# A change to a kernel

A Trainium2 kernel in raw Bass. Each change is traced through the code before it is run; then its result is given, and at the end why.

## The inputs

The reference program's inputs, by name, type and shape:

~~~text
x: float32 [4, 256, 256]
ctx_2048: float32 [4, 256, 256]
L0_ffn_router_weight: float32 [16, 256]
L0_ffn_router_bias: float32 [16]
L0_ffn_gate_up_proj: float32 [16, 256, 512]
L0_ffn_gate_up_proj_bias: float32 [16, 512]
L0_ffn_down_proj: float32 [16, 256, 256]
L0_ffn_down_proj_bias: float32 [16, 256]
~~~

## The kernel

This version passes the check below. Parts that the changes do not touch are left out, as marked.

~~~python
# ... lines 1 to 3 stand in the diff
F32 = mybir.dt.float32
F32R = mybir.dt.float32r
BF16 = mybir.dt.bfloat16
U32 = mybir.dt.uint32
ALU = mybir.AluOpType
ACT = mybir.ActivationFunctionType
AX = mybir.AxisListType
P = 128
NEG = -1.0e30
# ... lines 13 to 15 left out
TOP_K = 4
def xattn_moe(nc, x, ctx_in, w_router, b_router, w_gu, b_gu, w_dn, b_dn, score_dram, out):
    B, S, D = x.shape
    E = w_router.shape[0]
    H = 16
    HD = D // H
    PAIRS = H // 2
    T = B * S
    NT = T // P
    TB = S // P
    KD = D // P
    F = w_dn.shape[1]
    FD = F // P
    SC = 1.0 / HD ** 0.5
    ST = 64
    GRP = 512
    NG = T // GRP
    CH = NG * FD
    UNITS = 6
    ST_RING, P_RING = 4, 12
    assert (B, TB, KD, FD, NG) == (4, 2, 2, 2, 2)
    with ExitStack() as es:
        def sb(name, shape, dt=F32):
            return es.enter_context(nc.sbuf_tensor(name, shape, dt))
# ... lines 40 to 51 stand in the diff
        mv = sb("mv", [P, NT, 2])
        var_eps = sb("var_eps", [P, 2, NT])
        rstd = sb("rstd", [P, 2, NT])
        shift = sb("shift", [P, 2, NT])
# ... lines 56 to 58 left out
        q_t = sb("q_t", [P, 2, PAIRS, S], F32R)
        k_t = sb("k_t", [P, 2, PAIRS, 2, S], F32R)
        v_aug = sb("v_aug", [P, 2, TB, H, 32])
        neg_max = sb("neg_max", [P, 2, TB, 2, PAIRS])
        max_t = sb("max_t", [H, 2, S], F32R)
        prob = sb("prob", [P, P_RING, 512])
        o_t = sb("o_t", [P, 4, S])
# ... lines 66 to 79 left out
        lg2 = sb("lg2", [P, NT, 2 * E])
        logits = sb("logits", [P, NT, E])
        top8 = sb("top8", [P, NT, 8])
        idx8 = sb("idx8", [P, NT, 8], U32)
        idx_f = sb("idx_f", [P, NT, TOP_K])
        top_d = sb("top_d", [P, NT, TOP_K])
        top_e = sb("top_e", [P, NT, TOP_K])
# ... lines 87 to 92 left out
        score_sT = sb("score_sT", [P, T], F32R)
        score_t = sb("score_t", [64 + E, T])
        score_b = q_stack[:, 0, :, :, :].bitcast(F32).rearrange("p t h c -> p t (h c)")
# ... lines 96 to 108 left out
        x_in = [sem(f"x_in{b}") for b in range(B)]
        ctx_dma = [sem(f"ctx_in{b}") for b in range(B)]
# ... lines 111 to 113 left out
        consts = sem("consts")
# ... lines 115 to 134 left out
        pv_done = sem("pv_done")
        o_evac = sem("o_evac")
        y_ready = sem("y_ready")
        topd_ready = sem("topd_ready")
        tope_ready = sem("tope_ready")
        score_ready = sem("score_ready")
        score_t_ready = sem("score_t_ready")
        score_out = sem("score_out")
# ... lines 143 to 148 stand in the diff
        gu_done = sem("gu_done")
        g_ready = sem("g_ready")
        u_ready = sem("u_ready")
# ... lines 152 to 162 left out
        def fwait(eng, s, n):
            if not isinstance(n, int) or n > 0:
                eng.wait_ge(s, n)
        def slot(b):
            def of(kind, batch, numbers):
                return [(kind, batch, n) for n in numbers]
            old = b - 1
            if b + 1 < B:
                new = b + 1
                order = [("T", new, (0, 1, 2)), ("V", old, (4,)), ("T", new, (3,)), ("S", b, (0,)), ("V", old, (5,)),
                         ("T", new, (4, 5)), ("V", old, (6,)), ("T", new, (6,)), ("S", b, (1,)), ("V", old, (7,)),
                         ("T", new, (7,)), ("X", new, (0, 1)), ("O", old, (0,)), ("X", new, (2,)), ("O", old, (1,)),
                         ("S", b, (2,)), ("X", new, (3, 4)), ("V", b, (0,)), ("X", new, (5, 6)), ("S", b, (3,)),
                         ("V", b, (1,)), ("X", new, (7, 8, 9)), ("S", b, (4,)), ("V", b, (2,)), ("X", new, (10, 11)),
                         ("S", b, (5,)), ("V", b, (3,)), ("M", new, (0,))]
            else:
                order = [("V", old, (4, 5)), ("S", b, (0,)), ("Y", 0, (0,)), ("Y", 1, (0,)), ("V", old, (6,)),
                         ("L", 0, (0,)), ("V", old, (7,)), ("S", b, (1,)), ("O", old, (0, 1)), ("S", b, (2,)),
                         ("V", b, (0, 1)), ("S", b, (3,)), ("V", b, (2, 3)), ("R", 0, (0,)), ("S", b, (4, 5)),
                         ("Y", 2, (0,)), ("V", b, (4, 5, 6, 7)), ("O", b, (0, 1))]
            return [u for kind, batch, numbers in order if batch >= 0 for u in of(kind, batch, numbers)]
        steps = [("T", 0, n) for n in range(8)] + [("X", 0, n) for n in range(12)] + [("M", 0, 0)]
        for b in range(B):
            steps += slot(b)
        late = [("Y", B - 1, 0), ("L", 1, 0), ("R", 1, 0)]
        PARTS = [(0, NT // 2), (NT // 2, NT)]
        def t_use(n):
            return n // 4, (n // 2) % 2, n % 2
        def x_use(n):
# ... lines 192 to 194 left out
            return 1, n // 4, 2 * (n % 4), 2, S
# ... lines 196 to 199 left out
        uses = [u for u in steps + late if u[0] in "TXMOYLR"]
        slot_of = {u: i for i, u in enumerate(uses)}
        emptied = []
        n_act = n_dve = 0
        for kind, _, n in uses:
            if kind == "T" and t_use(n)[2] == 1:
                n_act += 2
                emptied.append((work_act, n_act))
# ... lines 208 to 217 stand in the diff
            def load_weights(e, par):
                sp.dma_start(raw_gu[:, par, :, :], w_gu[e].rearrange("(k p) n -> p k n", p=P)
                             ).then_inc(raw_in[par], 16)
                sp.dma_start(raw_dn[:, par, :, :], w_dn[e].rearrange("(k p) n -> p k n", p=P)
                             ).then_inc(raw_in[par], 16)
            def load_scores(e, par, tg):
                sp.dma_start(score_b[:, par, tg * GRP:(tg + 1) * GRP],
                             score_dram[e, tg * GRP:(tg + 1) * GRP].partition_broadcast(P)
                             ).then_inc(score_in[par][tg], 16)
            for b in range(B):
# ... lines 228 to 239 left out
            for b in range(B):
                sp.wait_ge(*emptied[slot_of[("M", b, 0)]])
# ... lines 242 to 245 left out
            for part in range(2):
                lo, hi = PARTS[part]
                sp.wait_ge(score_t_ready, part + 1)
# ... lines 249 to 256 stand in the diff
                    sp.wait_ge(w_hi, 2 * e + 2)
                    sp.wait_ge(w_lo, 3 * e + 3)
                    load_weights(e + 2, par)
                    for tg in range(NG):
                        sp.wait_ge(us_ready, CH * e + FD * (tg + 1))
                        load_scores(e + 2, par, tg)
# ... lines 263 to 268 left out
        def _(pool):
            done = [0]
            def step(ins):
                done[0] += 1
                ins.then_inc(pool_step, 1)
            def settle():
                pool.wait_ge(pool_step, done[0])
            step(pool.memset(ident[:, :], 0.0))
            settle()
# ... lines 278 to 283 stand in the diff
                pool.tensor_tensor(rstd[:, which, t], var_eps[:, which, t], neg_half[:, :], ALU.pow
                                   ).then_inc(rstd_ready, 1)
            def stack_pads(par):
                for t in range(TB):
                    pool.memset(q_stack[:, par, t, :, 32:48].bitcast(F32), 0.0).then_inc(consts, 1)
                    pool.memset(k_stack[:, par, t, :, 32:48].bitcast(F32), 0.0).then_inc(consts, 1)
                pool.wait_ge(consts, 1 + 6 * par + 4)
                for t in range(TB):
                    pool.memset(k_stack[:, par, t, :, 32:33].bitcast(F32), 1.0).then_inc(consts, 1)
            def dup(b):
# ... lines 294 to 297 left out
                pool.tensor_scalar(qs[:, :, 48:64], qs[:, :, 0:16].bitcast(F32), 1.0, 1.0, ALU.mult, ALU.mult
                                   ).then_inc(stack_dup, 1)
                pool.tensor_scalar(ks[:, :, 16:32], ks[:, :, 0:16].bitcast(F32), 1.0, 1.0, ALU.mult, ALU.mult
                                   ).then_inc(stack_dup, 1)
# ... lines 302 to 308 stand in the diff
                                       1.0, 1.0, ALU.mult, ALU.mult).then_inc(v_ready, 1)
            def select(u):
                pool.wait_ge(exp_done, u + 1)
                w, n = (S, 2) if u % UNITS < 4 else (P, 4)
# ... lines 313 to 318 stand in the diff
                                   raw_gu[:, par, k, :].rearrange("p (d g) -> p g d", g=2),
                                   gu_hi[:, par, k, :, :].bitcast(F32), ALU.subtract).then_inc(w_lo, 1)
            def lo_dn(e, par):
# ... lines 322 to 324 left out
            def key_pads(par, v):
                rows = slice(64 - 64 * v, 128 - 64 * v)
                pool.memset(k_t[rows, par, :, v, :].bitcast(F32), 0.0).then_inc(k_pads, 1)
            stack_pads(0)
            settle()
# ... lines 330 to 334 left out
            step(pool.memset(ident_b[:, :], 0.0))
            step(pool.memset(mask_diag[:, :, :], 0.0))
            settle()
            pool.affine_select(out=ident_b[:, :], in_=ident_b[:, :], compare_op=ALU.not_equal, fill=1.0, base=0,
                               pattern=[[-1, P]], channel_multiplier=1).then_inc(consts, 1)
            pool.affine_select(out=mask_diag[:, :, :], in_=mask_diag[:, :, :], compare_op=ALU.is_ge, fill=NEG,
                               base=0, pattern=[[0, 4], [-1, P]], channel_multiplier=1).then_inc(consts, 1)
            for b in range(1, B):
                rsqrt(b, 0)
            pool.memset(v_aug[:, :, :, :, HD:32].rearrange("p a t h c -> p (a t h) c"), 0.0).then_inc(v_pads, 1)
            pool.wait_ge(v_pads, 1)
            pool.memset(v_aug[:, :, :, :, HD:HD + 1].rearrange("p a t h c -> p (a t h) c"), 1.0
                        ).then_inc(v_pads, 1)
            values(0)
            for par in (1,):
                for t in range(TB):
                    pool.memset(q_stack[:, par, t, :, 32:48].bitcast(F32), 0.0).then_inc(consts, 1)
                    pool.memset(k_stack[:, par, t, :, 32:48].bitcast(F32), 0.0).then_inc(consts, 1)
                pool.wait_ge(consts, 13)
                for t in range(TB):
                    pool.memset(k_stack[:, par, t, :, 32:33].bitcast(F32), 1.0).then_inc(consts, 1)
            pool.wait_ge(consts, 15)
            for v in range(2):
                key_pads(1, v)
                pool.wait_ge(k_pads, v + 2)
# ... lines 360 to 365 stand in the diff
            for kind, b, n in steps:
                if kind == "S":
                    u = 2 * UNITS * b + 2 * n
                    select(u)
                    select(u + 1)
                    if n == 2:
                        if 2 <= b + 1 < B:
# ... lines 373 to 388 stand in the diff
                    fwait(pool, h_ready, n - 1)
                    pool.tensor_tensor(glu[:, c % 2, :], gate[:, c % 2, :], sig[:, c % 2, :],
                                       ALU.mult).then_inc(glu_ready, 1)
                    if not last and c < 2:
# ... lines 393 to 405 stand in the diff
                          ).then_inc(ctx_dma[0], 16)
            def stack_high(b):
                par = b % 2
                if b >= 2:
                    act.wait_ge(work_full, slot_of[("T", b - 2, 7)] + 1)
# ... lines 411 to 413 left out
                act.activation(ks[:, :, 0:16], ctx_tok[:, TB * b:TB * b + TB, :]
                               .rearrange("p t (h d) -> p (t h) d", h=H), ACT.Copy).then_inc(stack_hi, 1)
                act.wait_ge(q_norm_ready, TB * (b + 1))
                act.activation(qs[:, :, 0:16], q_norm[:, par, :, :]
                               .rearrange("p t (h d) -> p (t h) d", h=H), ACT.Copy).then_inc(stack_hi, 1)
            def keys_out(b, n):
                t, half, _ = t_use(n)
                u = ("T", b, n)
                act.wait_ge(work_full, slot_of[u] + 1)
                if b >= 2:
                    act.wait_ge(st_full, 2 * UNITS * (b - 1))
                src = ps[:, work_bank(u), :].rearrange("p (a q) -> p a q", a=4)
                for v in range(2):
                    rows = slice(64 * v, 64 * v + 64)
                    act.activation(k_t[rows, b % 2, 4 * half:4 * half + 4, v, t * P:(t + 1) * P], src[rows],
                                   ACT.Copy).then_inc(work_act, 1)
# ... lines 430 to 452 stand in the diff
            def split_dn(e, par):
                act.activation(dn_hi[:, par, :, :], raw_dn[:, par, :, :], ACT.Copy).then_inc(w_hi, 1)
            stack_high(0)
            for kind, b, n in steps:
                if kind == "T" and t_use(n)[2] == 1:
                    keys_out(b, n)
                    if b == 0 and n == 7:
                        stack_high(1)
# ... lines 461 to 478 stand in the diff
                act.activation(h_hi[:, c, :], hid[:, c, :], ACT.Copy).then_inc(hhi_ready, 1)
# ... lines 480 to 494 stand in the diff
                        if not first:
                            act.wait_ge(gu_done, CH * e)
                        split_gu(e + 1, 1 - par)
                    if not last and c == 2:
                        if not first:
                            act.wait_ge(dn_done, CH * e)
                        split_dn(e + 1, 1 - par)
            expert(0, 0, True, False)
            expert(1, 1, False, False)
            with act.Fori(1, E // 2 - 1) as i:
                expert(2 * i, 0, False, False)
                expert(2 * i + 1, 1, False, False)
            expert(E - 2, 0, False, False)
            expert(E - 1, 1, False, True)
            high_half(CH * E - 1, CH - 1)
            for tg in range(NG):
                act.wait_ge(dn_done, CH * E - 2 * (NG - 1 - tg))
                act.activation(out_t[:, tg, 0, :], ps[:, acc_bank(tg, 0), :], ACT.Copy).then_inc(outt_ready[0], 1)
        @block.vector
        def _(dve):
            done = [0]
            def step(ins):
                done[0] += 1
                ins.then_inc(dve_step, 1)
            def settle():
                dve.wait_ge(dve_step, done[0])
            def row_stats(i):
                step(dve.bn_stats(stats[:, i, :], x_tok[:, i, :]))
            def variance(b, which):
                settle()
                for i in range(TB * b, TB * b + TB):
                    step(dve.bn_aggr(mv[:, i, :], stats[:, i, :]))
                settle()
                t = slice(TB * b, TB * b + TB)
                dve.tensor_scalar(var_eps[:, which, t], mv[:, t, 1], EPS, None, ALU.add).then_inc(var_ready, 1)
            def norm_shift(b, which):
                dve.wait_ge(rstd_ready, B * which + b + 1)
# ... lines 532 to 556 left out
            def queries_out(b, n):
                t, half, _ = t_use(n)
                u = ("T", b, n)
                dve.wait_ge(work_full, slot_of[u] + 1)
                if b >= 2:
                    dve.wait_ge(st_full, 2 * UNITS * (b - 1))
# ... lines 563 to 565 left out
            def row_max(b, n):
                t, s, p0, np_, keys = x_use(n)
                u = ("X", b, n)
                dve.wait_ge(work_full, slot_of[u] + 1)
                if b >= 2 and n == 0:
                    dve.wait_ge(work_full, slot_of[("M", b - 2, 0)] + 1)
                dve.tensor_reduce(neg_max[:, b % 2, t, s, p0:p0 + np_],
                                  ps[:, work_bank(u), :].rearrange("p (a k) -> p a k", k=keys),
                                  AX.X, ALU.max, negate=True).then_inc(work_dve, 1)
            def max_rows_t(b):
                u = ("M", b, 0)
                dve.wait_ge(work_full, slot_of[u] + 1)
                if b >= 2:
                    dve.wait_ge(max_rows[b % 2], 32 * (b // 2))
                dve.tensor_copy(max_t[:, b % 2, :], ps[0:H, work_bank(u), 0:S]).then_inc(work_dve, 1)
            def attn_out(b, t):
                u = ("O", b, t)
                i = TB * b + t
                dve.wait_ge(work_full, slot_of[u] + 1)
# ... lines 585 to 591 left out
                dve.wait_ge(*emptied[slot_of[u]])
# ... lines 593 to 616 left out
            def router(part):
                lo, hi = PARTS[part]
# ... lines 619 to 621 left out
                dve.wait_ge(work_full, slot_of[u] + 1)
                dve.tensor_copy(lg2[:, t, :], ps[:, work_bank(u), 0:m * 2 * E].rearrange("p (t c) -> p t c", t=m)
                                ).then_inc(work_dve, 1)
                dve.wait_ge(*emptied[slot_of[u]])
# ... lines 626 to 633 left out
                dve.tensor_tensor(top_d[:, t, :], top8[:, t, 0:TOP_K], top8[:, t, 0:1].to_broadcast([P, m, TOP_K]),
                                  ALU.subtract).then_inc(topd_ready, 1)
# ... lines 636 to 644 left out
                dve.wait_ge(tope_ready, part + 1)
# ... lines 646 to 667 left out
            def scores_out(part, n):
                u = ("R", part, n)
                tiles = range(*PARTS[part])
                cols = slice(tiles[0] * P, (tiles[-1] + 1) * P)
                w = len(tiles) * P
                dve.wait_ge(work_full, slot_of[u] + 1)
                dve.tensor_copy(score_t[64:64 + E, cols], ps[64:64 + E, work_bank(u), 0:w]).then_inc(score_t_ready, 1)
                dve.tensor_copy(score_sT[:, cols], ps[:, work_bank(u), 0:w]).then_inc(work_dve, 1)
# ... lines 676 to 689 left out
            for kind, b, n in steps:
# ... lines 691 to 696 left out
                elif kind == "M":
                    max_rows_t(b)
                    if b == 0:
# ... lines 700 to 703 left out
                        step(dve.tensor_copy(bdn_tmp[:, :], bdn_raw[:, :]))
                        step(dve.tensor_copy(bdn_st[0:2 * E, :], bdn_raw[0:2 * E, :]))
                        settle()
                        step(dve.tensor_tensor(bdn_st[2 * E:3 * E, :], bdn_raw[2 * E:3 * E, :],
                                               bdn_tmp[2 * E:3 * E, :].bitcast(F32), ALU.subtract))
                elif kind == "O":
# ... lines 710 to 712 left out
                elif kind == "S":
                    if n == 2 and b + 2 < B:
                        queries(b + 2)
                    if n == 4 and b + 2 < B:
# ... lines 717 to 719 left out
                elif kind == "Y":
                    tokens_low(b)
                elif kind == "L":
                    router(b)
                elif kind == "R":
                    scores_out(b, n)
            tokens(B - 1)
            def low_half(n, c):
                dve.wait_ge(hhi_ready, n + 1)
                fwait(dve, dn_done, n - 3)
                dve.tensor_tensor(h_lo[:, c, :], hid[:, c, :], h_hi[:, c, :].bitcast(F32), ALU.subtract
                                  ).then_inc(hlo_ready, 1)
            def hidden(n, c):
                dve.wait_ge(glu_ready, n + 1)
                dve.wait_ge(us_ready, n + 1)
# ... lines 735 to 741 stand in the diff
                    b0 = 2 * (c % 2)
                    dve.wait_ge(gu_done, n + 1)
                    fwait(dve, glu_ready, n - 1)
                    dve.tensor_scalar(gate[:, c % 2, :], ps[:, b0, :], bias_g[:, f, bass.ds(e, 1)], LIMIT,
                                      ALU.add, ALU.min).then_inc(g_ready, 1)
# ... lines 747 to 758 stand in the diff
                    if not (first and c == 0):
# ... lines 760 to 773 stand in the diff
            for tg in range(NG):
                dve.wait_ge(dn_done, N - 2 * (NG - 1 - tg))
                dve.tensor_copy(out_t[:, tg, 1, :], ps[:, acc_bank(tg, 1), :]).then_inc(outt_ready[1], 1)
            for j in range(4):
                dve.wait_ge(out_tr, j + 1)
                dve.tensor_tensor(out_sb[:, 2 * j:2 * j + 2, :], ps[:, j, :].rearrange("p (t d) -> p t d", t=2),
                                  x_tok[:, 2 * j:2 * j + 2, :], ALU.add).then_inc(out_ready, 1)
        @block.tensor
# ... lines 782 to 789 stand in the diff
                    pe.wait_ge(consts, (7, 15)[b % 2])
                    pe.wait_ge(stack_lo, 2 * b + 2)
                    pe.wait_ge(stack_dup, 2 * b + 2)
                t, half, which = t_use(n)
                bank = claim(("T", b, n))
                src = (q_stack, k_stack)[which]
                for j in range(4):
                    pair = 4 * half + j
                    tr = pe.transpose(ps[:, bank, j * P:(j + 1) * P],
# ... lines 799 to 801 left out
            def row_scores(b, n):
                t, s, p0, np_, keys = x_use(n)
                bank = claim(("X", b, n))
                if n in (0, 4):
                    for last in (4 * t + 2, 4 * t + 3):
                        pe.wait_ge(*emptied[slot_of[("T", b, last)]])
                if n == 0:
                    pe.wait_ge(k_pads0, 1)
                    pe.wait_ge(k_pads, 2 * min(b, 1) + 1)
                    pe.wait_ge(consts, 9)
                for j in range(np_):
                    pe.matmul(ps[:, bank, j * keys:(j + 1) * keys],
                              q_t[:, b % 2, p0 + j, t * P:(t + 1) * P],
                              k_t[:, b % 2, p0 + j, s, 0:keys], start=(j == 0), stop=True,
                              skip_group_check=True)
                diag = ps[:, bank, :].rearrange("p (a k) -> p a k", k=keys)[:, :, keys - P:keys]
                pe.matmul(diag, ident_b[:, :], mask_diag[:, 0:np_, :], start=False, stop=True,
                          skip_group_check=True).then_inc(work_full, 1)
            def maxima_t(b):
                bank = claim(("M", b, 0))
                pe.wait_ge(*emptied[slot_of[("X", b, 11)]])
                for t in range(TB):
                    tr = pe.transpose(ps[0:H, bank, t * P:(t + 1) * P],
                                      neg_max[:, b % 2, t, :, :].rearrange("p s a -> p (s a)"), ident[:, :])
                tr.then_inc(work_full, 1)
            def scores(b, n):
                if n == 0:
                    pe.wait_ge(max_rows[b % 2], 32 * (b // 2 + 1))
                u = 2 * UNITS * b + 2 * n
# ... lines 831 to 836 stand in the diff
                        pair = 4 * s2 + p0 + j
                        mm = pe.matmul(ps[:, (u + v) % ST_RING, j * w:(j + 1) * w],
                                       k_t[:, b % 2, pair, s, kt * P:(kt + 1) * P],
                                       q_t[:, b % 2, pair, q0:S], start=True, stop=True)
                    mm.then_inc(st_full, 1)
# ... lines 842 to 868 stand in the diff
            def tokens_t(b):
                bank = claim(("Y", b, 0))
                pe.wait_ge(y_ready, TB * (b + 1))
                for k in range(KD):
                    for t in range(TB):
                        tr = pe.transpose(ps[:, bank, (TB * k + t) * P:(TB * k + t + 1) * P],
                                          y[:, TB * b + t, k * P:(k + 1) * P], ident[:, :])
                tr.then_inc(work_full, 1)
            def router_logits(part):
                lo, hi = PARTS[part]
                bank = claim(("L", part, 0))
                pe.wait_ge(*emptied[slot_of[("Y", (hi - 1) // TB, 0)]])
                for i in range(lo, hi):
                    for k in range(KD):
                        for half in (y_hi, y_lo):
                            mm = pe.matmul(ps[:, bank, (i - lo) * 2 * E:(i - lo + 1) * 2 * E],
                                           half[:, k, i * P:(i + 1) * P], wr_t[:, k, :],
                                           start=(k == 0 and half is y_hi), stop=(k == KD - 1 and half is y_lo))
                mm.then_inc(work_full, 1)
            def scores_tr(part, n):
                bank = claim(("R", part, n))
                pe.wait_ge(score_ready, part + 1)
                for j, i in enumerate(range(*PARTS[part])):
                    tr = pe.transpose(ps[:, bank, j * P:(j + 1) * P], score_st[:, i, :].bitcast(F32), ident[:, :])
                tr.then_inc(work_full, 1)
            pe.wait_ge(consts, 1)
            pe.wait_ge(small_in, 96)
            for k in range(KD):
                pe.transpose(ps[:, 7, k * E:(k + 1) * E], wr_sb[:, k * P:(k + 1) * P], ident[0:E, 0:E])
            for g in range(2):
                for f in range(FD):
                    at = KD * E + (g * FD + f) * E
                    tr = pe.transpose(ps[:, 7, at:at + E], bgu_sb[:, 2 * f * P + g:2 * (f + 1) * P:2],
                                      ident[0:E, 0:E])
            tr.then_inc(small_t, 1)
            for kind, b, n in steps:
# ... lines 905 to 914 left out
                elif kind == "O":
                    output(b, n)
                elif kind == "Y":
                    tokens_t(b)
                elif kind == "L":
                    router_logits(b)
                elif kind == "R":
                    scores_tr(b, n)
            def gate_up(e, par, c):
                n = CH * e + c
                tg, f = c // FD, c % FD
                b0 = 2 * (c % 2)
                fwait(pe, u_ready, n - 1)
# ... lines 928 to 930 left out
                tok = slice(tg * GRP, (tg + 1) * GRP)
                for g in range(2):
                    for k in range(KD):
                        hi = gu_hi[:, par, k, g, f * P:(f + 1) * P]
                        lo = gu_lo[:, par, k, g, f * P:(f + 1) * P]
                        o = ps[:, b0 + g, :]
                        pe.matmul(o, hi, y_hi[:, k, tok], start=(k == 0), stop=False)
                        pe.matmul(o, hi, y_lo[:, k, tok], start=False, stop=False)
                        mm = pe.matmul(o, lo, y_hi[:, k, tok], start=False, stop=(k == KD - 1))
                mm.then_inc(gu_done, 1)
            def down(n, e, par, c):
                tg, f = c // FD, c % FD
                pe.wait_ge(hlo_ready, n + 1)
                pe.wait_ge(w_lo, 3 * e + 3)
                for m in range(KD):
                    hi = dn_hi[:, par, f, m * P:(m + 1) * P]
                    lo = dn_lo[:, par, f, m * P:(m + 1) * P]
                    o = ps[:, acc_bank(tg, m), :]
                    pe.matmul(o, hi, h_hi[:, c, :], start=False, stop=True, skip_group_check=True)
# ... lines 950 to 955 stand in the diff
                              score_sT[:, tg * GRP:(tg + 1) * GRP], start=True, stop=True, skip_group_check=True)
            def expert(e, par, first):
                for c in range(CH):
# ... lines 959 to 981 stand in the diff
            with pe.Fori(1, E // 2) as i:
                expert(2 * i, 0, False)
                expert(2 * i + 1, 1, False)
            down(CH * E - 2, E - 1, 1, 2)
            def outputs_back(j):
                tg = j // 2
                pe.wait_ge(u_ready, CH * E)
                pe.wait_ge(outt_ready[0], tg + 1)
                pe.wait_ge(outt_ready[1], tg + 1)
                for a in range(2):
                    for m in range(KD):
                        col = ((2 * j + a) % 4) * P
                        tr = pe.transpose(ps[:, j, (a * KD + m) * P:(a * KD + m + 1) * P],
                                          out_t[:, tg, m, col:col + P], ident[:, :])
# ... lines 996 to 1003 left out
def kernel(**inputs):
    import numpy as _np
    import concourse.bacc as _bacc
    from concourse import mybir as _mybir
    from concourse.bass_utils import run_bass_kernel_spmd as _run
    nc = _bacc.Bacc("TRN2", target_bir_lowering=False, num_devices=1)
    arrays, args = {}, []
    for name in _INS:
        a = _np.ascontiguousarray(inputs[name])
        arrays[f"in_{name}_dram"] = a
        args.append(nc.dram_tensor(f"in_{name}_dram", a.shape, _mybir.dt.from_np(a.dtype), kind="ExternalInput").ap())
    tokens = args[0].shape[0] * args[0].shape[1]
    scores = nc.dram_tensor("scores_dram", (args[2].shape[0], tokens), _mybir.dt.float32, kind="Internal").ap()
# ... lines 1017 to 1020 left out
~~~

## The check

Each version is built for the chip and then run in the instruction-level simulator with its race detector on. The run must end, and the outputs must be finite and agree with the reference within bounds. A version can fail by a data race, a semaphore race, a deadlock, NaN or inf, wrong values, a read of memory that it has not written, or a refusal by the build. The simulator fills memory that was never written with NaN and refuses most reads of bytes that still belong to an earlier tile. The race detector takes semaphore waits and drains, with what follows from them, as order. Queue order serves between TensorE's matmuls and transposes, except in the row-tile case below; on another engine it does not order a compute instruction's write after an earlier compute instruction's read, whatever the distance. It also counts as data races, when nothing orders them, two engines on one PSUM bank and 32-partition quadrant, reads included; two matmuls from different row tiles of one tiling mode into one bank and quadrant; and two Pool instructions in which different Q7 cores both read or both write the same 16 partitions, the cores being counted from each operand's start partition. A wait on an engine's compute instruction covers its earlier compute instructions. Most reads of SBUF or PSUM bytes last written under another tensor's name are refused, padding included.

## Change 1, to the kernel above

~~~diff
--- before.py
+++ after.py
@@ -1,3 +1,4 @@
+import math
 from contextlib import ExitStack
 import concourse.bass as bass
 from concourse import mybir
@@ -40,12 +41,15 @@
         def sem(name):
             return es.enter_context(nc.semaphore(name))
         ps = es.enter_context(nc.psum_tensor("ps", [P, 8, 512], F32))
-        WORK, PVB = 4, 6
+        SCORE, WORK, PVB = (0, 1, 2, 3), (4, 5, 6), 7
         ident = sb("ident", [P, P])
         ident_b = sb("ident_b", [P, P], BF16)
         mask_diag = sb("mask_diag", [P, 4, P], BF16)
         iota_e = sb("iota_e", [P, E])
         neg_half = sb("neg_half", [P, TB])
+        euler = sb("euler", [P, NT // 2, TOP_K])
+        sel_f = sb("sel_f", [P, 2, P])
+        sel = sb("sel", [P, 2, P], F32R)
         x_tok = sb("x_tok", [P, NT, D])
         ctx_tok = sb("ctx_tok", [P, NT, D])
         stats = sb("stats", [P, NT, 6])
@@ -143,6 +147,8 @@
         yhi_ready = sem("yhi_ready")
         ylo_ready = sem("ylo_ready")
         score_in = [[sem(f"score_in{p}{g}") for g in range(NG)] for p in range(2)]
+        sel_full = sem("sel_full")
+        score_sel = sem("score_sel")
         raw_in = [sem("raw_in0"), sem("raw_in1")]
         w_hi = sem("w_hi")
         w_lo = sem("w_lo")
@@ -208,10 +214,24 @@
             else:
                 n_dve += 1
                 emptied.append((work_dve, n_dve))
+        bank_of, before = [], []
+        last_use = {}
+        for i, (kind, b, _) in enumerate(uses):
+            free = WORK if i < len(uses) - len(late) else WORK[:2]
+            if b == 0 and kind in "TX":
+                free = WORK + SCORE
+            bank = min(free, key=lambda k: last_use.get(k, -1))
+            bank_of.append(bank)
+            before.append(last_use.get(bank))
+            last_use[bank] = i
+            if uses[i] == ("X", 0, 11):
+                first_batch = dict(last_use)
+            if i == len(uses) - len(late) - 1:
+                attention_last = dict(last_use)
         def work_bank(use):
-            return WORK + slot_of[use] % 2
+            return bank_of[slot_of[use]]
         def acc_bank(tg, m):
-            return (PVB, WORK)[tg] + m
+            return (6, 4)[tg] + m
         block = es.enter_context(nc.Block())
         @block.sync
         def _(sp):
@@ -249,8 +269,9 @@
                 sp.dma_start(score_dram[:, lo * P:hi * P], score_t[64:64 + E, lo * P:hi * P]
                              ).then_inc(score_out, 16)
                 sp.wait_ge(score_out, 16 * (part + 1))
-                for par in range(2):
-                    load_scores(par, par, part)
+                if part == 0:
+                    for par in range(2):
+                        load_scores(par, par, 0)
             with sp.Fori(0, E // 2 - 1) as i:
                 for par in range(2):
                     e = 2 * i + par
@@ -278,6 +299,7 @@
             pool.affine_select(out=ident[:, :], in_=ident[:, :], compare_op=ALU.not_equal, fill=1.0, base=0,
                                pattern=[[-1, P]], channel_multiplier=1).then_inc(consts, 1)
             step(pool.memset(neg_half[:, :], -0.5))
+            step(pool.memset(euler[:, :, :], math.e))
             def rsqrt(b, which):
                 pool.wait_ge(var_ready, B * which + b + 1)
                 t = slice(TB * b, TB * b + TB)
@@ -302,7 +324,7 @@
             def values(b):
                 pool.wait_ge(ctx_dma[b], 16)
                 if b >= 2:
-                    pool.wait_ge(pv_done, 4 * (b - 1))
+                    pool.wait_ge(pv_done, 2 * (b - 1))
                 for t in range(TB):
                     pool.tensor_scalar(v_aug[:, b % 2, t, :, 0:HD],
                                        ctx_tok[:, TB * b + t, :].rearrange("p (h d) -> p h d", h=H),
@@ -313,6 +335,11 @@
                 blk = prob[:, u % P_RING, :].rearrange("p (h q) -> p h q", q=w)[:, :, 0:P]
                 pool.affine_select(out=blk, in_=blk, compare_op=ALU.is_ge, fill=0.0, base=0,
                                    pattern=[[0, n], [1, P]], channel_multiplier=-1).then_inc(sel_done, 1)
+            def top_exp(part):
+                lo, hi = PARTS[part]
+                pool.wait_ge(topd_ready, part + 1)
+                pool.tensor_tensor(top_e[:, lo:hi, :], euler[:, :, :], top_d[:, lo:hi, :], ALU.pow
+                                   ).then_inc(tope_ready, 1)
             def lo_gu(e, par, k):
                 pool.wait_ge(w_hi, 2 * e + 1)
                 pool.tensor_tensor(gu_lo[:, par, k, :, :],
@@ -360,6 +387,13 @@
             dup(1)
             pool.iota(iota_e[:, :], pattern=[[1, E]], base=0, channel_multiplier=0,
                       allow_small_or_imprecise_dtypes=True).then_inc(consts, 1)
+            step(pool.memset(sel_f[:, :, :], 0.0))
+            for row in (0, E):
+                settle()
+                step(pool.affine_select(out=sel_f[:, :, :], in_=sel_f[:, :, :], compare_op=ALU.not_equal, fill=1.0,
+                                        base=-row, pattern=[[-1, 2], [0, P]], channel_multiplier=1))
+            settle()
+            pool.tensor_scalar(sel[:, :, :], sel_f[:, :, :], 1.0, 1.0, ALU.mult, ALU.mult).then_inc(consts, 1)
             values(1)
             pool.memset(bdn_st[:, :].bitcast(F32), 0.0).then_inc(small_pads, 1)
             pool.memset(score_st[:, :, :].bitcast(F32), 0.0).then_inc(small_pads, 1)
@@ -373,16 +407,16 @@
                             values(b + 1)
                         if b >= 1:
                             rsqrt(b - 1, 1)
-                    if n == 3 and b == 0:
-                        lo_gu(0, 0, 0)
-                    if n == 4 and b == 0:
-                        lo_gu(0, 0, 1)
+                    if n in (4, 5) and b == 1:
+                        lo_gu(0, 0, n - 4)
                     if n == 3 and b + 2 < B:
                         dup(b + 2)
-                    if n == 5 and b == 0:
+                    if n == 3 and b == 2:
                         lo_dn(0, 0)
+                    if n == 1 and b == B - 1:
+                        top_exp(0)
             rsqrt(B - 1, 1)
-            def expert(e, par, last):
+            def expert(e, par, first, last):
                 for c in range(CH):
                     n = CH * e + c
                     pool.wait_ge(sig_ready, n + 1)
@@ -393,13 +427,15 @@
                         lo_gu(e + 1, 1 - par, c)
                     if not last and c == 2:
                         lo_dn(e + 1, 1 - par)
-            expert(0, 0, False)
-            expert(1, 1, False)
+                    if first and c == 1:
+                        top_exp(1)
+            expert(0, 0, True, False)
+            expert(1, 1, False, False)
             with pool.Fori(1, E // 2 - 1) as i:
-                expert(2 * i, 0, False)
-                expert(2 * i + 1, 1, False)
-            expert(E - 2, 0, False)
-            expert(E - 1, 1, True)
+                expert(2 * i, 0, False, False)
+                expert(2 * i + 1, 1, False, False)
+            expert(E - 2, 0, False, False)
+            expert(E - 1, 1, False, True)
         @block.scalar
         def _(act):
             act.dma_start(ctx_tok[:, 0:TB, :], ctx_in[0].rearrange("(t p) d -> p t d", p=P)
@@ -430,23 +466,20 @@
             def exp_unit(u):
                 act.wait_ge(st_full, u + 1)
                 if u >= P_RING:
-                    act.wait_ge(pv_done, 2 * (u // UNITS - 1))
+                    act.wait_ge(pv_done, u // UNITS - 1)
                 act.activation(prob[:, u % P_RING, :], ps[:, u % ST_RING, :], ACT.Exp,
                                scale=SC).then_inc(exp_done, 1)
-            def output_t(b, g):
-                act.wait_ge(pv_done, 4 * b + g + 1)
+            def output_t(b, s2):
+                act.wait_ge(pv_done, 2 * b + s2 + 1)
                 if b >= 1:
                     act.wait_ge(work_full, slot_of[("O", b - 1, TB - 1)] + 1)
-                act.activation(o_t[:, g, :], ps[:, PVB + g % 2, 0:S], ACT.Copy).then_inc(o_evac, 1)
+                act.activation(o_t[:, 2 * s2:2 * s2 + 2, :], ps[:, PVB, :].rearrange("p (g q) -> p g q", g=2),
+                               ACT.Copy).then_inc(o_evac, 1)
             def tokens_high(b):
                 act.wait_ge(work_full, slot_of[("Y", b, 0)] + 1)
                 act.activation(y_hi[:, :, b * S:(b + 1) * S],
                                ps[:, work_bank(("Y", b, 0)), :].rearrange("p (k s) -> p k s", k=KD), ACT.Copy
                                ).then_inc(yhi_ready, 1)
-            def top_exp(part):
-                lo, hi = PARTS[part]
-                act.wait_ge(topd_ready, part + 1)
-                act.activation(top_e[:, lo:hi, :], top_d[:, lo:hi, :], ACT.Exp).then_inc(tope_ready, 1)
             def split_gu(e, par):
                 act.activation(gu_hi[:, par, :, :, :], raw_gu[:, par, :, :].rearrange("p k (d g) -> p k g d", g=2),
                                ACT.Copy).then_inc(w_hi, 1)
@@ -461,18 +494,17 @@
                 elif kind == "S":
                     exp_unit(2 * UNITS * b + 2 * n)
                     exp_unit(2 * UNITS * b + 2 * n + 1)
-                    if n == 1 and b == 0:
+                    if n == 3 and b == 1:
                         act.wait_ge(raw_in[0], 32)
                         split_gu(0, 0)
+                    if n == 4 and b == 1:
                         split_dn(0, 0)
                     if n == 3 and b + 2 < B:
                         stack_high(b + 2)
-                elif kind == "V" and n % 2:
-                    output_t(b, n // 2)
+                elif kind == "V" and n % 4 == 3:
+                    output_t(b, n // 4)
                 elif kind == "Y":
                     tokens_high(b)
-                if kind == "S" and b == B - 1 and n == 2:
-                    top_exp(0)
             def high_half(n, c):
                 act.wait_ge(h_ready, n + 1)
                 fwait(act, dn_done, n - 3)
@@ -480,15 +512,18 @@
             def expert(e, par, first, last):
                 for c in range(CH):
                     n = CH * e + c
-                    if first and c == 1:
-                        top_exp(1)
+                    if first and c == 3:
+                        for j in range(2):
+                            act.wait_ge(sel_full, j + 1)
+                            act.activation(score_b[:, j, GRP:T], ps[:, acc_bank(1, j), :], ACT.Copy
+                                           ).then_inc(score_sel, 1)
                     act.wait_ge(g_ready, n + 1)
                     fwait(act, glu_ready, n - 1)
                     act.activation(sig[:, c % 2, :], gate[:, c % 2, :], ACT.Sigmoid, scale=ALPHA
                                    ).then_inc(sig_ready, 1)
                     if first and c == 0:
                         tokens_high(B - 1)
-                    if not (first and c == 0):
+                    else:
                         high_half(n - 1, (c - 1) % CH)
                     if not last and c == 0:
                         act.wait_ge(raw_in[1 - par], 16 * (e + par) + 32)
@@ -735,7 +770,7 @@
                 fwait(dve, hlo_ready, n - 3)
                 dve.tensor_tensor(hid[:, c, :], up_s[:, c % 2, :], glu[:, c % 2, :], ALU.mult
                                   ).then_inc(h_ready, 1)
-            def expert(e, par, first):
+            def expert(e, par, first, second):
                 for c in range(CH):
                     n = CH * e + c
                     tg, f = c // FD, c % FD
@@ -747,12 +782,18 @@
                     fwait(dve, us_ready, n - 1)
                     dve.tensor_scalar(up[:, c % 2, :], ps[:, b0 + 1, :], bias_u[:, f, bass.ds(e, 1)],
                                       LIMIT + 1.0, ALU.add, ALU.min).then_inc(u_ready, 1)
+                    if first and c == 2:
+                        scores_out(1, 0)
                     if not (first and c == 0):
                         hidden(n - 1, (c - 1) % CH)
                     dve.wait_ge(u_ready, n + 1)
                     fwait(dve, h_ready, n - 1)
-                    if f == 0:
-                        dve.wait_ge(score_in[par][tg], 8 * (e - par) + 16)
+                    if f == 0 and tg == 0:
+                        dve.wait_ge(score_in[par][0], 8 * (e - par) + 16)
+                    elif f == 0 and second:
+                        dve.wait_ge(score_sel, e + 1)
+                    elif f == 0:
+                        dve.wait_ge(score_in[par][1], 8 * (e - par))
                     dve.scalar_tensor_tensor(up_s[:, c % 2, :], up[:, c % 2, :], 1.0 - LIMIT,
                                              score_b[:, par, tg * GRP:(tg + 1) * GRP], ALU.max, ALU.mult
                                              ).then_inc(us_ready, 1)
@@ -760,14 +801,13 @@
                         low_half(n - 1, (c - 1) % CH)
                     if first and c == 0:
                         tokens_low(B - 1)
+                    if first and c == 1:
                         router(1)
-                    if first and c == 1:
-                        scores_out(1, 0)
-            expert(0, 0, True)
-            expert(1, 1, False)
+            expert(0, 0, True, True)
+            expert(1, 1, False, True)
             with dve.Fori(1, E // 2) as i:
-                expert(2 * i, 0, False)
-                expert(2 * i + 1, 1, False)
+                expert(2 * i, 0, False, False)
+                expert(2 * i + 1, 1, False, False)
             N = CH * E
             hidden(N - 1, CH - 1)
             low_half(N - 1, CH - 1)
@@ -782,8 +822,8 @@
         def _(pe):
             def claim(use):
                 i = slot_of[use]
-                if i >= 2:
-                    pe.wait_ge(*emptied[i - 2])
+                if before[i] is not None:
+                    pe.wait_ge(*emptied[before[i]])
                 return work_bank(use)
             def stacks_t(b, n):
                 if n == 0:
@@ -831,6 +871,8 @@
                 s2, i = n // 3, 2 * (n % 3)
                 fwait(pe, exp_done, u + 2 - ST_RING)
                 for v in range(2):
+                    if u < ST_RING:
+                        pe.wait_ge(*emptied[first_batch[u + v]])
                     s, p0, np_, kt, q0 = st_unit(i + v)
                     w = S - q0
                     for j in range(np_):
@@ -842,27 +884,29 @@
             def weigh(b, n):
                 g, gg, s2 = n // 2, (n // 2) % 2, n // 4
                 sg = 2 * b + s2
+                col = (g % 2) * S
                 pe.wait_ge(sel_done, UNITS * (sg + 1))
                 pe.wait_ge(v_ready, TB * (b + 1))
                 if b == 0 and n == 0:
                     pe.wait_ge(v_pads, 2)
                     pe.wait_ge(small_done, 1)
-                if n % 2 == 0:
-                    fwait(pe, o_evac, 4 * b + g - 1)
+                if n % 4 == 0:
+                    fwait(pe, o_evac, sg)
                 for j in (0, 1) if n % 2 == 0 else (2, 3):
                     s, a = j % 2, j // 2
                     h = 4 * g + j
                     rows = slice(32 * j, 32 * j + 32)
                     p0 = prob[:, (sg * UNITS + 2 * gg + s) % P_RING, a * S:(a + 1) * S]
                     p1 = prob[:, (sg * UNITS + 4 + s) % P_RING, (2 * gg + a) * P:(2 * gg + a + 1) * P]
-                    pe.matmul(ps[rows, PVB + g % 2, 0:S], v_aug[:, b % 2, 0, h, :], p0, start=True, stop=True)
-                    mm = pe.matmul(ps[rows, PVB + g % 2, P:S], v_aug[:, b % 2, 1, h, :], p1,
+                    pe.matmul(ps[rows, PVB, col:col + S], v_aug[:, b % 2, 0, h, :], p0, start=True, stop=True,
+                              skip_group_check=True)
+                    mm = pe.matmul(ps[rows, PVB, col + P:col + S], v_aug[:, b % 2, 1, h, :], p1,
                                    start=False, stop=True, skip_group_check=True)
-                if n % 2:
+                if n % 4 == 3:
                     mm.then_inc(pv_done, 1)
             def output(b, t):
                 bank = claim(("O", b, t))
-                pe.wait_ge(o_evac, 4 * (b + 1))
+                pe.wait_ge(o_evac, 2 * (b + 1))
                 for g in range(4):
                     tr = pe.transpose(ps[:, bank, g * P:(g + 1) * P], o_t[:, g, t * P:(t + 1) * P], ident[:, :])
                 tr.then_inc(work_full, 1)
@@ -950,6 +994,11 @@
                     pe.matmul(o, hi, h_lo[:, c, :], start=False, stop=True, skip_group_check=True)
                     mm = pe.matmul(o, lo, h_hi[:, c, :], start=False, stop=True, skip_group_check=True)
                 mm.then_inc(dn_done, 1)
+            def select_scores():
+                pe.wait_ge(consts, 17)
+                for e in range(2):
+                    pe.matmul(ps[:, acc_bank(1, e), :], sel[:, e, :], score_sT[:, GRP:T], start=True, stop=True
+                              ).then_inc(sel_full, 1)
             def bias_terms(tg):
                 for m in range(KD):
                     pe.matmul(ps[:, acc_bank(tg, m), :], bdn_st[:, m * P:(m + 1) * P],
@@ -959,23 +1008,26 @@
                     n = CH * e + c
                     if first and c == 0:
                         pe.wait_ge(exp_done, 2 * B * UNITS)
+                    if first and c == 2:
+                        router_logits(1)
                     gate_up(e, par, c)
-                    if first and c == 0:
+                    if first and c == 1:
                         tokens_t(B - 1)
-                    if first and c == 1:
-                        router_logits(1)
-                        pe.wait_ge(*emptied[slot_of[("L", 1, 0)] - 1])
                     if first and c == 2:
+                        pe.wait_ge(*emptied[slot_of[("R", 0, 0)]])
+                        pe.wait_ge(*emptied[attention_last[6]])
+                        pe.wait_ge(o_evac, 2 * B)
+                        bias_terms(0)
+                    if first and c == 3:
                         scores_tr(1, 0)
-                        pe.wait_ge(*emptied[slot_of[("R", 0, 0)]])
-                        pe.wait_ge(o_evac, 4 * B)
-                        bias_terms(0)
+                        pe.wait_ge(*emptied[slot_of[("R", 1, 0)]])
+                        select_scores()
                     if c >= 2:
                         down(n - 2, e, par, c - 2)
                     elif not first:
                         down(n - 2, e - 1, 1 - par, c + 2)
                     if first and c == 3:
-                        pe.wait_ge(*emptied[slot_of[("R", 1, 0)]])
+                        pe.wait_ge(score_sel, 2)
                         bias_terms(1)
             expert(0, 0, True)
             expert(1, 1, False)
~~~

### Trace

1. Hunks in order.
- `math` import.
- Banks: `SCORE` 0-3, `WORK` 4-6, `PVB` 7. New SBUF `euler`, `sel_f`, `sel` (64 + 1024 + 1024 bytes per partition).
- New semaphores `sel_full`, `score_sel`.
- Bank table `bank_of`, `before`, `first_batch`, `attention_last`; `acc_bank` becomes `(6, 4)[tg] + m`.
- SP: scores of part 1 are no longer loaded for experts 0 and 1.
- Pool: `euler` memset, `values` count, `top_exp` on Pool, building `sel`, moved `lo_gu`/`lo_dn`.
- ACT: new `pv_done` counts, `output_t` per half batch, moved splits, copies PSUM to `score_b`.
- DVE: `scores_out(1, 0)` and `router(1)` move, `score_sel` wait, new `score_in` count.
- PE: `claim`, first-batch waits, `weigh` in one bank, `select_scores`, expert 0 order.

2. Bank table. The T uses of batch 0 (slots 0-7) take 4,5,6,0,1,2,3,4. X 0..11 (slots 8-19) take 5,6,0,1,2,3,4,5,6,0,1,2. So `first_batch` is {4:14, 5:15, 6:16, 0:17, 1:18, 2:19, 3:13}. Does the first score unit overwrite an unread bank? `pe.wait_ge(*emptied[first_batch[u + v]])` covers u=0 (banks 0,1) and u=2 (banks 2,3). Each earlier use of a bank is chained by `before[i]`. M of batch 0 is slot 20 and gets bank 4, waiting on slot 14. Later uses rotate over 4-6, and scores keep 0-3 through `exp_done`. Closed.

3. Did the old `emptied[i - 2]` wait order anything else? `row_scores` waits on its own T uses, `maxima_t` on X 11, `router_logits` on its last Y, `output` on `o_evac`. `work_full` still rises in slot order, and DVE still takes Y, L, R in that order, so `emptied` counts remain true.

4. `weigh`. For n=0..3 (s2=0), g=0 writes columns 0-255 and g=1 columns 256-511 of bank 7, four quadrants each. The second `start=True` in a quadrant clears that bank's bits; is a sum lost? In a quadrant both matmuls of g=0 precede g=1's first, so that group is finished. The Trainium skill's PSUM page says that only bits are cleared, not data, so columns 0-255 stay. The start=False matmul at `col + P` meets bits its partner just set. ACT then reads all 512 columns, all written.

5. Counts. `pv_done` rises once per s2. Unit 12 needs `u // UNITS - 1` = 1, which is sg 0, the owner of ring slots 0-5. Unit 47 needs 6, sg 5, the owner of 35. `values(2)` needs 2, so batch 0 is done. `fwait(pe, o_evac, sg)`: sg 1 needs 1 and sg 7 needs 7, every earlier evacuation. `output` needs 2(b+1). All agree. The `o_t` overwrite waits on O(b-1, 1), which PE issues before V(b, 0), so there is no cycle.

6. `sel`. The value tested is p - row - j; row 0 sets p=j, row E sets p=E+j. Each step has a `settle()` between. Does `consts` reach 17? ident 1, stack pads to 7, ident_b and mask_diag to 9, par 1 to 15, iota 16, sel 17. It is the last increment of the count, on one engine. The sum of rows e and E+e must be the score: `bdn_st[0:2 * E]` holds the rounded bias in both row blocks and 2E:3E its remainder, which fits score rows high, low, high. The lines that fill `score_st` are left out; with that layout the matmul restores the score. `sel` is written as F32R by the same `tensor_scalar` form as `dup`.

7. `top_exp` on Pool. `euler` is written under `step`, and the `settle()` after `stack_pads(0)` waits for it. `pow` of e by `top_d` is the exponential; shapes are [P, 4, 4] both. Operands are in SBUF, so the GpSimd ban on PSUM is respected. Part 0: Pool waits for `topd_ready` 1 after select of S(3,1). DVE meets L0 before O(2), and PE issues L0 before S(3,1). PE's L0 needs Y1, whose y needs `rsqrt(1, 1)` at S(2,2), already past. No cycle.

8. Moved weight splits. ACT splits at S(1,3) and S(1,4), giving `w_hi` 1 and 2. Pool takes `lo_gu` at S(1,4), S(1,5) and `lo_dn` at S(2,3). `w_lo` still reaches 3 in the same order before the expert loops.

9. Expert 0, walked through.
- PE: gate_up(0), gate_up(1), Y3; then L1 after Y3 is emptied; gate_up(2) needs `u_ready` 1.
- DVE c=0 ends in `tokens_low(3)`, fed by ACT `tokens_high(3)` at c=0. DVE c=1 does hidden(0), low_half(0), then `router(1)`.
- `router(1)` needs `tope_ready` 2. Pool at c=1 needs `sig_ready` 2 and `w_hi` 3; ACT gives both without the router.
- PE c=2: bias_terms(0) then down(0), `hlo_ready` 1 met.
- PE c=3: gate_up(3) needs `u_ready` 2; scores_tr needs `score_ready` 2. DVE c=2 runs `scores_out(1, 0)` after `u_ready` 3, so PE goes on to `select_scores`.
- ACT c=2 needs h_ready 2, issued by DVE hidden(1) before its wait on `score_sel`. ACT c=3 then copies and raises `score_sel` to 2. DVE issues up_s(2), low_half(1); PE down(1), then bias_terms(1).
No instruction waits on its own successor.

10. Banks in that stretch. Late uses sit in 4 and 5. `select_scores` writes 4 and 5 after `emptied` of R1, which covers Y3 and L1. bias_terms(1) waits on `score_sel` 2, so both ACT reads are over. bias_terms(0) enters 6 after `attention_last[6]` and 7 after `o_evac` 8. Gate/up use 0-3 after `exp_done` 48. No bank has two engines at once.

11. `score_b` aliases `q_stack[:, 0]`. ACT's new write follows `sel_full` from PE, which comes after PE's T(2, 7) read of those bytes; PE had waited on the stack writers. The skill's PSUM page says matmuls complete in program order. DVE reads j=0 after `score_sel` 1 and j=1 after 2. The next DMA over them waits for `us_ready` CH*e + 4, hence after that read.

12. `score_in[par][1]`: the first load is now expert 2 or 3, count 16; the wait is 8*(2-0) = 16 and 8*(3-1) = 16. Expert 4 gives 32. The DRAM source is complete because SP waits for `score_out` 32 before its loop.

13. Space grows by about 2.1 KB per partition; the total cannot be formed with buffers left out. Left-out lines that read `pv_done` or `o_evac` cannot be checked; every printed use was rescaled.

14. Weighing. No step left a fault. The riskiest new access is ACT's write of `score_b[:, j, GRP:T]` with the reuse of banks 4 and 5, closed by `pe.wait_ge(score_sel, 2)` and `dve.wait_ge(score_sel, e + 1)`. The expected result is a pass, with a small remainder for SBUF space and unseen counts.

Verdict before the run: it passes the check (chance of passing: 84 in 100).

### Result

The version passed the check.

## Why change 1 passed

A near version failed with a data race:

~~~text
PsumBankConflict: PSUM bank conflict (core 0): Activation READ(ps) and the earlier PE WRITE(ps) both use PSUM bank 7, partitions 0-31, and nothing orders them: the earlier instruction is PE instruction #188 and engine Activation is only synchronized with PE instructions through #173.
Prior Instruction I-2051 :  PE Matmult out=[dt.float32@ps_set+3968:[[4096, 32], [1, 128]]] in=[dt.float32@prob_set+2304:[[6144, 128], [1, 128]], dt.float32@v_aug_set+640:[[2048, 128], [1, 32]]] start_tensor_calc=False stop_tensor_calc=True tile_size=(128, 32) tile_position=(0, 0) 
[cut]
~~~

From that version to this one (the hunks that bear on the fault; 2 others are left out):

~~~diff
--- before.py
+++ after.py
@@ -467,12 +467,13 @@
                 act.wait_ge(st_full, u + 1)
                 if u >= P_RING:
-                    act.wait_ge(pv_done, 2 * (u // UNITS - 1))
+                    act.wait_ge(pv_done, u // UNITS - 1)
                 act.activation(prob[:, u % P_RING, :], ps[:, u % ST_RING, :], ACT.Exp,
                                scale=SC).then_inc(exp_done, 1)
-            def output_t(b, g):
-                act.wait_ge(pv_done, 4 * b + g + 1)
+            def output_t(b, s2):
+                act.wait_ge(pv_done, 2 * b + s2 + 1)
                 if b >= 1:
                     act.wait_ge(work_full, slot_of[("O", b - 1, TB - 1)] + 1)
-                act.activation(o_t[:, g, :], ps[:, PVB, (g % 2) * S:(g % 2 + 1) * S], ACT.Copy).then_inc(o_evac, 1)
+                act.activation(o_t[:, 2 * s2:2 * s2 + 2, :], ps[:, PVB, :].rearrange("p (g q) -> p g q", g=2),
+                               ACT.Copy).then_inc(o_evac, 1)
             def tokens_high(b):
                 act.wait_ge(work_full, slot_of[("Y", b, 0)] + 1)
@@ -501,6 +502,6 @@
                     if n == 3 and b + 2 < B:
                         stack_high(b + 2)
-                elif kind == "V" and n % 2:
-                    output_t(b, n // 2)
+                elif kind == "V" and n % 4 == 3:
+                    output_t(b, n // 4)
                 elif kind == "Y":
                     tokens_high(b)
@@ -890,6 +891,6 @@
                     pe.wait_ge(v_pads, 2)
                     pe.wait_ge(small_done, 1)
-                if n % 2 == 0:
-                    fwait(pe, o_evac, 4 * b + g - 1)
+                if n % 4 == 0:
+                    fwait(pe, o_evac, sg)
                 for j in (0, 1) if n % 2 == 0 else (2, 3):
                     s, a = j % 2, j // 2
@@ -902,9 +903,9 @@
                     mm = pe.matmul(ps[rows, PVB, col + P:col + S], v_aug[:, b % 2, 1, h, :], p1,
                                    start=False, stop=True, skip_group_check=True)
-                if n % 2:
+                if n % 4 == 3:
                     mm.then_inc(pv_done, 1)
             def output(b, t):
                 bank = claim(("O", b, t))
-                pe.wait_ge(o_evac, 4 * (b + 1))
+                pe.wait_ge(o_evac, 2 * (b + 1))
                 for g in range(4):
                     tr = pe.transpose(ps[:, bank, g * P:(g + 1) * P], o_t[:, g, t * P:(t + 1) * P], ident[:, :])
~~~

The easiest place to break was bank 7. The change packs both halves of a pair of head groups there (`col = (g % 2) * S`), so g=0 and g=1 share one bank in every quadrant.

The near version kept a per-group handshake: `mm.then_inc(pv_done, 1)` at `n % 2`, and `fwait(pe, o_evac, 4 * b + g - 1)`, which for g=1 does not demand the evacuation of g=0. The message's write decodes to g=1: 3968 = 7*512 + 256 + 128, with `prob` at 2304 = 4*512 + 256 and `v_aug` at 640 = 512 + 4*32 (head 4). The Activation read, likely `output_t` of g=0 over columns 0-255, was ordered only through PE #173, not #188. Disjoint columns do not help: the stated check and the PSUM skill page count conflicts by bank and quadrant.

This version raises `pv_done` only at `n % 4 == 3`, after both groups. ACT reads the whole bank once, and PE enters the next half batch only after `fwait(pe, o_evac, sg)`. Before the change the groups alternated banks with `PVB + g % 2`, so PE could write one while ACT read the other. The message shows only bank 7; chip behaviour of the near version is not run.

The trace in hindsight. The forecast was right. Step 5 decided it: `pv_done` once per s2 and `o_evac` at sg close the bank 7 handshake, although neither it nor step 4 asked whether ACT could read one half while PE writes the other.

Step 11 is false in "PE's T(2, 7) read of those bytes": n=7 gives `which` 1, so it reads `k_stack`; the last `q_stack` read of batch 2 is T(2, 6). The ordering it wanted still holds.

Step 6 guessed the `score_st` layout (lines left out), step 8 the `lo_dn` increment, step 10 part of the Y evacuation; step 13 left the space total open. The pass settles these doubts for the build and simulator.

To carry over. When two groups that used separate PSUM banks are packed into one bank, check that the evacuating engine's read waits for the last write of both (or that the second group's first write waits for the evacuation of the first), and that the next write waits for that read, since disjoint columns of one bank and quadrant still conflict.
